# A change to a kernel

A Trainium2 kernel in raw Bass. Each change is traced through the code before it is run; then its result is given, and at the end why.

## The inputs

The reference program's inputs, by name, type and shape:

~~~text
x: float32 [2500, 512]
src: int32 [40000]
dst: int32 [40000]
edge_type_10: int32 [40000]
edge_weight: float32 [40000]
L0_gnn_Wq: float32 [2, 512, 512]
L0_gnn_bq: float32 [2, 512]
L0_gnn_Wk: float32 [2, 512, 512]
L0_gnn_bk: float32 [2, 512]
L0_gnn_Wv: float32 [2, 512, 512]
L0_gnn_bv: float32 [2, 512]
L0_gnn_Ws: float32 [2, 512, 512]
L0_gnn_bs: float32 [2, 512]
L0_gnn_W1: float32 [512, 1024]
L0_gnn_b1: float32 [1024]
L0_gnn_W2: float32 [1024, 512]
L0_gnn_b2: float32 [512]
L0_gnn_ln_g: float32 [512]
L0_gnn_ln_b: float32 [512]
~~~

## The kernel

This version passes the check below. Parts that the changes do not touch are left out, as marked.

~~~python
import concourse.bass as bass
from concourse import mybir
from contextlib import ExitStack
F32 = mybir.dt.float32
F32R = mybir.dt.float32r
U8 = mybir.dt.uint8
I32 = mybir.dt.int32
ALU = mybir.AluOpType
ACT = mybir.ActivationFunctionType
AX = mybir.AxisListType
P = 128
NODES, EDGES, C, HEADS, LAYERS = 2500, 40000, 512, 8, 2
HID = 2 * C
D = C // HEADS
KC = C // P
# ... lines 16 to 18 left out
TPS = 2
SE = TPS * P
EDGE_ROWS = -(-EDGES // SE)
STEPS = EDGE_ROWS + BLOCKS - 1
TILES = STEPS * TPS
STEP_GROUPS = 2
TABLE = STEP_GROUPS * P
CHUNKS = P // HEADS
CT = TILES // CHUNKS
SLOTS = CT * P
HALF = 8
BODY = 2 * HALF
# ... lines 31 to 36 stand in the diff
AGG = C + HEADS
DVE_HEADS2 = 5
XS = 4
LOCALS = 4
BIASES = 4
KEY_BIAS = slice(96, 98)
NONE = 255
OUTS = 3
SIDE = 3 * KC + 1
PER_STEP = -(-OUTS * SIDE // HALF)
# ... lines 47 to 49 left out
assert STEPS % BODY == 0 and TILES % CHUNKS == 0 and STEPS + HALF <= TABLE
# ... lines 51 to 54 left out
class Phase:
# ... lines 56 to 59 left out
    def ps(self, name, shape):
        return self.stack.enter_context(self.nc.psum_tensor(f"{self.tag}_{name}", shape, F32))
# ... lines 62 to 67 left out
def chain(eng, sem):
    count = [0]
    def link(ins):
        count[0] += 1
        ins.then_inc(sem, 1)
        eng.wait_ge(sem, count[0])
    return link
def eight_values(nc, engine, row, n, largest):
    return nc.values_load_multi_w_load_instructions(
        row[0:1, bass.ds(n, HALF)], engines=[engine], min_val=0, max_val=largest,
        skip_runtime_bounds_check_because="made on the chip as the number of a block, below BLOCKS for every step")[1]
def build_constants(nc, k):
    with ExitStack() as stack:
        ph = Phase(nc, stack, "const")
# ... lines 82 to 84 left out
        with nc.Block() as block:
# ... lines 86 to 90 left out
            def _(dve):
                link = chain(dve, steps)
                nc.vector.memset(k.ones[:], 1.0)
# ... lines 94 to 106 left out
def first_keys(nc, k):
    with ExitStack() as stack:
        ph = Phase(nc, stack, "keys0")
# ... lines 110 to 114 left out
        xt = ph.sb("xt", [P, XS, 2, KC, P], F32R)
        k_out = ph.sb("k_out", [P, KS, C])
        raw = ph.sb("raw", [P, 2, KC, C])
        flat_xt = lambda b, part: xt[:, b % XS, part].rearrange("p c n -> p (c n)")
        matrices = (k.Wk, k.Wq, k.Wv, k.Ws)
        split_at = (w_k, k.wq, k.w_v, k.w_skip)
        bias_rows = (k.bq, k.bv, k.bs)
        half = lambda i: slice(i * KC // 2, (i + 1) * KC // 2)
# ... lines 123 to 129 left out
        before, steps_before = ph.sb("before", [P, BLOCKS, BLOCKS]), ph.sb("steps_before", [P, BLOCKS, BLOCKS])
# ... lines 131 to 150 left out
        xt_ps = [ph.ps(f"xt_ps{i}", [P, C]) for i in range(2)]
        out_ps = [ph.ps(f"out_ps{i}", [P, C]) for i in range(2)]
        big = ph.ps("big", [P, 3 * STEP_GROUPS * TPS * P])
        small = ph.ps("small", [P, 512])
# ... lines 155 to 160 left out
        turned, hi_ready, lo_ready, product, out_done = (ph.sem(n) for n in ("turned", "hi_ready", "lo_ready", "product", "out_done"))
# ... lines 162 to 176 left out
        with nc.Block() as block:
            @block.sync
            def _(sp):
# ... lines 180 to 187 left out
                for b in range(BLOCKS):
# ... lines 189 to 191 left out
                    if b == 8:
                        sp.wait_ge(rows_split, 1)
                        for i in range(len(bias_rows)):
                            sp.dma_start(k.bias[32 * i + 1:32 * i + 2, :].bitcast(F32), rows_lo[32 * i:32 * i + 1, :].bitcast(F32)
# ... lines 196 to 200 left out
                    sp.dma_start(k.xt_d[b * P:(b + 1) * P, :], xt[:, b % XS].rearrange("p a c n -> p (a c n)").bitcast(F32)
# ... lines 202 to 220 left out
            def _(pool):
                pool.wait_ge(w_hi, 1)
                nc.gpsimd.tensor_tensor(k.wq[1][:], raw[:, 1], k.wq[0][:].bitcast(F32), ALU.subtract).then_inc(w_lo, 1)
# ... lines 224 to 234 left out
            def _(pe):
# ... lines 236 to 281 left out
                last.then_inc(product, 1)
                for b in range(1, BLOCKS):
# ... lines 284 to 288 left out
                    key_product(b, range(KC), True, True).then_inc(product, 1)
                    if b == 1:
                        pe.wait_ge(counted, 1)
                        nc.tensor.matmul(small[:, 0:BLOCKS + 1], k.ones[:], count[:], start=True, stop=True).then_inc(summed, 1)
# ... lines 293 to 299 left out
            def _(act):
                def load_x(b):
                    act.dma_start(x[:, b % XS, :], k.x[b * P:(b + 1) * P, :]).then_inc(x_in[b % XS], 16)
                def high_part(b):
                    act.wait_ge(turned, b + 1)
                    if b >= XS:
                        act.wait_ge(product, b - XS + 1)
                        act.wait_ge(xt_stored[b % XS], 16 * (b // XS))
                    nc.scalar.activation(flat_xt(b, 0), xt_ps[b % 2][:], ACT.Copy).then_inc(hi_ready, 1)
                def weight_high(i):
                    act.wait_ge(raw_in[i], 16)
                    nc.scalar.activation(split_at[i][0][:], raw[:, i % 2], ACT.Copy).then_inc(w_hi, 1)
# ... lines 312 to 325 left out
                for i in range(2):
                    act.wait_ge(k_raw_in[i], 16)
                    nc.scalar.activation(w_k[0][:, half(i)], raw[:, 0, half(i)], ACT.Copy).then_inc(k_hi, 1)
# ... lines 329 to 349 left out
            def _(dve):
# ... lines 351 to 353 left out
                def low_part(b):
                    dve.wait_ge(hi_ready, b + 1)
                    v.tensor_tensor(flat_xt(b, 1), xt_ps[b % 2][:], flat_xt(b, 0).bitcast(F32), ALU.subtract).then_inc(lo_ready, 1)
                def take_keys(b):
# ... lines 358 to 362 left out
                    dve.wait_ge(product, b + 1)
                    v.tensor_tensor(k_out[:, u, :], out_ps[b % 2][:], bias_k[:], ALU.add).then_inc(out_done, 1)
                def low_rows():
                    dve.wait_ge(rows_hi, 1)
                    for i in range(len(bias_rows)):
                        at = slice(32 * i, 32 * i + 1)
                        last = v.tensor_tensor(rows_lo[at, :], rows_raw[at, :], k.bias[at, :].bitcast(F32), ALU.subtract)
                    last.then_inc(rows_split, 1)
                def count_below(first, stop):
                    for b in range(first, stop):
                        last = v.tensor_scalar(below[:, b, :], dst_f[:], float(b * P), 0.0, ALU.is_lt, ALU.add,
                                               accum_out=count[:, b:b + 1])
                    return last
                def sizes():
# ... lines 377 to 381 left out
                    link(v.tensor_scalar(stop_row[:], start[:, 1:], float(SE - 1), None, ALU.add))
# ... lines 383 to 385 left out
                    link(v.tensor_tensor(n_steps[:], stop_row[:], first_row[:], ALU.subtract))
                    link(v.tensor_tensor(passed[:], start[:, 1:], start[:, 0:BLOCKS], ALU.is_gt))
                    link(v.tensor_tensor(n_steps[:], n_steps[:], passed[:], ALU.mult))
                def ranks():
                    link(v.scalar_tensor_tensor(rank[:], n_steps[:], float(P), numbers, ALU.mult, ALU.subtract))
                    link(v.tensor_tensor(before[:], rank[:].unsqueeze(1).to_broadcast([P, BLOCKS, BLOCKS]),
                                         rank[:].unsqueeze(2).to_broadcast([P, BLOCKS, BLOCKS]), ALU.is_gt))
                    link(v.tensor_tensor(steps_before[:], before[:], n_steps[:].unsqueeze(1).to_broadcast([P, BLOCKS, BLOCKS]),
                                         ALU.mult))
                    link(v.tensor_reduce(steps_start[:], steps_before[:], AX.X, ALU.add))
                    link(v.tensor_tensor(steps_end[:], steps_start[:], n_steps[:], ALU.add))
                def blocks_of_steps():
                    v.tensor_copy(of_block[:, 0, :], numbers)
                    v.tensor_reduce(of_block[:, 1, :], before[:], AX.X, ALU.add)
                    v.tensor_tensor(of_block[:, 2, :], first_row[:], steps_start[:], ALU.subtract)
                    link(v.tensor_scalar(of_block[:, 3, :], numbers, float(P), float(-BLOCKS * P), ALU.mult, ALU.add))
                    for g in range(STEP_GROUPS):
                        last = v.tensor_scalar(step_no[:, g:g + 1], k.iota_col[:], float(g * P), None, ALU.add)
# ... lines 404 to 408 left out
                    link(v.tensor_tensor(active[:], active[:], begun[:], ALU.mult))
                def rows_of_steps():
                    for g in range(STEP_GROUPS):
                        last = v.tensor_tensor(picked[:, g], active[:, g].unsqueeze(1).to_broadcast([P, 4, BLOCKS]), of_block[:],
                                               ALU.mult)
                    link(last)
                    link(v.tensor_reduce(of_step[:].rearrange("p g i -> p (g i)"),
                                         picked[:].rearrange("p g i b -> p (g i) b"), AX.X, ALU.add))
                    link(v.tensor_tensor(row_no[:], of_step[:, :, 2], step_no[:], ALU.add))
                    link(v.tensor_scalar(row_no[:], row_no[:], float(EDGE_ROWS - 1), 0.0, ALU.min, ALU.max))
                    v.tensor_copy(row_i[:], row_no[:]).then_inc(rows_known, 1)
                    v.tensor_scalar(block_lo[:], of_step[:, :, 3], float(BLOCKS * P), None, ALU.add).then_inc(lo_known, 1)
                def order_of_blocks():
                    places = of_block[:, 1, :].unsqueeze(1).to_broadcast([P, BLOCKS, BLOCKS])
                    link(v.tensor_tensor(before[:], places, numbers.unsqueeze(2).to_broadcast([P, BLOCKS, BLOCKS]), ALU.is_equal))
                    link(v.tensor_tensor(before[:], before[:], numbers.unsqueeze(1).to_broadcast([P, BLOCKS, BLOCKS]), ALU.mult))
                    link(v.tensor_reduce(order[:], before[:], AX.X, ALU.add))
                    v.tensor_copy(k.order_row[:], order[0:1, :])
                def own_edges():
                    dve.wait_ge(edges_cast, 1)
                    dve.wait_ge(lo_known, 1)
                    for g in range(STEP_GROUPS):
                        last = v.tensor_scalar(local[:, g, :], sdst_f[:, g, :], block_lo[:, g:g + 1], None, ALU.subtract)
                    link(last)
                    link(v.tensor_scalar(inside[:], local[:], 0.0, None, ALU.is_ge))
                    link(v.scalar_tensor_tensor(inside[:], local[:], float(P), inside[:], ALU.is_lt, ALU.mult))
                def only_own(out, of, none):
                    link(v.scalar_tensor_tensor(out[:], of[:], float(-none), inside[:], ALU.add, ALU.mult))
                    return v.tensor_scalar(out[:], out[:], float(none), None, ALU.add)
# ... lines 438 to 459 left out
                def scale_starts():
                    v.tensor_scalar(fresh[:, 1:SLOTS], fresh[:, 1:SLOTS], -BIG, None, ALU.mult).then_inc(fresh_known, 1)
                def link_chunks():
# ... lines 463 to 470 left out
                    v.tensor_tensor(k.link_f[:, :, a], goes_on[:, :, a], whole_chunk[:, :, b], ALU.mult)
                    v.tensor_tensor(k.link_b[:, :, b], goes_on[:, :, a], whole_chunk[:, :, a], ALU.mult)
                    v.tensor_copy(k.seed_b[:, :, b], goes_on[:, :, a])
                    link(v.tensor_copy(k.seed_f[:], goes_on[:]))
                    for t in (k.link_f, k.link_b, k.seed_f, k.seed_b):
                        v.tensor_scalar(t[:], t[:], -1.0, BIG, ALU.add, ALU.mult)
                def weight_low(i):
                    dve.wait_ge(w_hi, i)
                    v.tensor_tensor(split_at[i][1][:], raw[:, i % 2], split_at[i][0][:].bitcast(F32), ALU.subtract)
                def between(b):
# ... lines 481 to 483 left out
                    elif b == 3:
                        blocks_of_steps()
                        rows_of_steps()
                    elif b == 4:
                        order_of_blocks()
                    elif b == 5:
                        low_rows()
                    elif b in (7, 8):
                        weight_low(b - 5)
                    elif b == 9:
                        own_edges()
                    elif b == 10:
                        local_numbers()
                        edge_keys()
                    elif b == 12:
                        take_tables()
                        spread_keys()
                    elif b == 16:
                        mark_starts()
                    elif b == 17:
                        scale_starts()
                    elif b == BLOCKS - 1:
# ... lines 506 to 510 left out
                for i in range(2):
                    dve.wait_ge(k_hi, i + 1)
                    v.tensor_tensor(w_k[1][:, half(i)], raw[:, 0, half(i)], w_k[0][:, half(i)].bitcast(F32),
                                    ALU.subtract).then_inc(k_lo, 1)
# ... lines 515 to 522 left out
def side_product(nc, out, xt, w, bias, ones, c, n):
    if c == KC:
        return nc.tensor.matmul(out, ones, bias, start=False, stop=True)
    a, b = ((0, 0), (0, 1), (1, 0))[n]
    return nc.tensor.matmul(out, xt[:, a, c, :], w[b][:, c, :], start=c == 0 and n == 0, stop=False)
def gather_rows(nc, k, pool, table, rows, sources, index, held, first_index, wait_index, asked, arrived, rows_used):
# ... lines 529 to 534 left out
    def gather_half(half, turn, times):
        wait_index(half, turn, times)
        for s in range(HALF):
# ... lines 538 to 541 left out
            for t in range(TPS):
                at = bass.IndirectOffsetOnAxis(ap=index[:, turn, s * TPS + t:s * TPS + t + 1], axis=0)
                nc.gpsimd.indirect_dma_start(rows[:, slot, t, :], None, table, at).then_inc(arrived[slot], 16)
# ... lines 545 to 549 left out
def score(nc, k, layer):
    with ExitStack() as stack:
        ph = Phase(nc, stack, f"score{layer}")
# ... lines 553 to 556 left out
        rows = in_work(RING * TPS * C).rearrange("p (r t n) -> p r t n", t=TPS, n=C)
        prod = in_work(PRODS * TPS * C).rearrange("p (r t n) -> p r t n", t=TPS, n=C)
        index = in_work(2 * HALF * TPS).bitcast(I32).rearrange("p (q n) -> p q n", q=2)
        later = layer > 0
        if later:
            with ExitStack() as early:
                early.enter_context(nc.sbuf_tensor("score_pad", [P, BLOCKS * 2 * C - 2 * KC * C], F32))
                w_raw = early.enter_context(nc.sbuf_tensor("score_w_raw", [P, 2, KC, C], F32))
        q = ph.sb("q", [P, BLOCKS * 2 * C], F32R)
        hot = ph.sb("hot", [P, 2, PAIR], F32R)
# ... lines 567 to 574 stand in the diff
        asked = ph.sem("asked")
        local_in = [ph.sem(f"local_in{i}") for i in range(LOCALS)]
        squared, hot_ready, q_ready = ph.sem("squared"), ph.sem("hot_ready"), ph.sem("q_ready")
        multiplied, dve_summed = ph.sem("multiplied"), ph.sem("dve_summed")
        xt_in = [ph.sem("xt_in0"), ph.sem("xt_in1")]
        base_in = ph.sem("base_in")
        q_product, q_high, q_split = ph.sem("q_product"), ph.sem("q_high"), ph.sem("q_split")
        v_product, v_done, v_stored = ph.sem("v_product"), ph.sem("v_done"), ph.sem("v_stored")
        skip_product, skip_done, skip_stored = ph.sem("skip_product"), ph.sem("skip_done"), ph.sem("skip_stored")
        if later:
# ... lines 585 to 587 left out
        LOOPS = STEPS // BODY
        FULL = (BLOCKS - 1) // 2
        PAIRS = HALF // HOT_STEPS
        assert FULL * 2 + 1 == BLOCKS - 1 and LOOPS == FULL + 2
        with nc.Block() as block:
            @block.gpsimd
            def _(pool):
                gather_rows(nc, k, pool, k.k_d, rows, k.src_t[:].rearrange("p s t -> p (s t)"), index, 1, first_index,
                            lambda half, turn, times: pool.wait_ge(index_ready, half + 1), asked, k.k_in, [multiplied])
            @block.sync
            def _(sp):
# ... lines 599 to 601 left out
                def first_node(place):
                    return sp.snap(sp.value_load(k.order_row[0:1, bass.ds(place, 1)], min_val=0, max_val=BLOCKS - 1) * P)
                def load_xt(node, u):
                    sp.dma_start(xt[:, u].rearrange("p a c n -> p (a c n)").bitcast(F32), k.xt_d[bass.ds(node, P), :]
                                 ).then_inc(xt_in[u], 16)
                def load_base(node):
                    sp.dma_start(skip[:], k.x[bass.ds(node, P), :]).then_inc(base_in, 16)
                def store_skip(half, place):
                    node = first_node(place)
                    sp.wait_ge(skip_done, half + 1)
                    sp.dma_start(k.skip_d[layer][bass.ds(node, P), :], skip[:]).then_inc(skip_stored, 16)
# ... lines 613 to 616 left out
                def run_half(half, q, skip_before, place, next_place, now_base):
# ... lines 618 to 621 left out
                    if now_base:
                        node = first_node(place)
# ... lines 624 to 630 left out
                    if place is not None:
                        node = first_node(place)
                        sp.wait_ge(v_done, half + 2)
                        sp.dma_start(k.v_d[bass.ds(node, P), :], v_out[:]).then_inc(v_stored, 16)
# ... lines 635 to 653 left out
                sp.wait_ge(v_done, 2)
                sp.dma_start(k.v_d[bass.ds(node, P), :], v_out[:]).then_inc(v_stored, 16)
# ... lines 656 to 658 left out
                        half = 2 * it + q
                        run_half(half, q, half, half + 1, half + 2, True)
                h = 2 * FULL
                run_half(h, 0, h, h + 1, 0, True)
                run_half(h + 1, 1, h + 1, 0, None, True)
                locals_of(h + 2, (0,))
                store_skip(h + 2, 0)
                locals_of(h + 2, (1, 2, 3))
                sp.wait_ge(v_stored, 16 * (BLOCKS + 1))
                sp.wait_ge(skip_stored, 16 * BLOCKS)
# ... lines 669 to 689 stand in the diff
                    for h in range(2):
                        half = 2 * it + h
                        u = 1 - h
                        items = {"all": range(OUTS * SIDE), "rest": range(SIDE, OUTS * SIDE), None: ()}[sides[h]]
                        places = eight_values(nc, mybir.EngineType.PE, k.place_row, HALF * half, BLOCKS - 1)
                        for s in range(HALF):
                            n = BODY * it + HALF * h + s
                            place = places[s]
                            if s % HOT_STEPS == 0:
# ... lines 699 to 721 stand in the diff
                    body(it, ("all", "all"))
                body(FULL, ("all", "rest"))
# ... lines 724 to 734 stand in the diff
                    nc.vector.tensor_reduce(
# ... lines 736 to 749 stand in the diff
                dve.sem_inc(dve_summed, PRODS + RING)
                dve.sem_inc(v_stored, 16)
                dve.sem_inc(v_done, 1)
                dve.sem_inc(skip_done, 1)
                def weight_low(i):
                    dve.wait_ge(w_hi, i + 1)
                    nc.vector.tensor_tensor(split_at[i][1][:], w_raw[:, i], split_at[i][0][:].bitcast(F32), ALU.subtract
                                            ).then_inc(w_lo, 1)
                def body(it, sides, last, weights=False):
                    for h in range(2):
                        half = 2 * it + h
                        n = BODY * it + HALF * h
                        ends = last and h == 1
# ... lines 763 to 769 stand in the diff
                            if s > 0:
                                add_up(n + s - 1, before, s - 1)
# ... lines 772 to 782 stand in the diff
                with dve.Fori(1, FULL) as it:
                    body(it, ((True, True), (True, True)), False)
                body(FULL, ((True, True), (True, False)), False)
# ... lines 786 to 798 stand in the diff
                                         ).then_inc(squared, 1)
                    act.wait_ge(squared, pair + 1)
                    nc.scalar.activation(hot[:, slot, :], hot[:, slot, :].bitcast(F32), ACT.Relu, bias=k.ones[:, 0:1], scale=-1.0
                                         ).then_inc(hot_ready, 1)
                def weight_high(i):
# ... lines 804 to 810 stand in the diff
                def body(it, sides, weights=False, ends=False):
                    for s in range(BODY):
                        half = 2 * it + s // HALF
# ... lines 814 to 827 stand in the diff
                    body(it, ((True, True), (True, True)))
                body(FULL, ((True, True), (False, True)))
                body(FULL + 1, ((False, False), (False, False)), False, True)
        ph.give_back()
def soften_collect(nc, k, layer):
    more = layer + 1 < LAYERS
    with ExitStack() as stack:
        ph = Phase(nc, stack, f"coll{layer}")
        seeds = [ph.sb(f"seeds{i}", [1, HEADS, CHUNKS]) for i in range(2)]
        carry = [ph.sb(f"carry{i}", [1, HEADS, CHUNKS]) for i in range(2)]
        carry_ch = [ph.sb(f"carry_ch{i}", [1, CHUNKS, HEADS]) for i in range(2)]
        carry_col = ph.sb("carry_col", [P, 2])
        rows = ph.sb("rows", [P, V_RING, TPS, C])
        TURNS = 2 * V_RING // HALF
        index = ph.sb("index", [P, TURNS, HALF * TPS], I32)
        hot = ph.sb("hot", [P, HOTS, HOT_STEPS * TPS, P])
# ... lines 844 to 852 left out
        if more:
# ... lines 854 to 858 left out
            xt = ph.sb("xt", [P, 2, 2, KC, P], F32R)
            x, skip = ph.sb("x", [P, C]), ph.sb("skip", [P, C])
            k_out = ph.sb("k_out", [P, 2, C])
            flat_xt = lambda u, part: xt[:, u, part].rearrange("p c n -> p (c n)")
            half_rows = lambda i: slice(i * KC // 2, (i + 1) * KC // 2)
            matrices, split_at = (k.Wk, k.Wq), (w_k, k.wq)
            bias_rows = (k.bq, k.bv, k.bs, k.bk)
        banks = ph.ps("banks", [P, 8, 512])
# ... lines 867 to 886 left out
        if more:
# ... lines 888 to 891 left out
            hi_ready, lo_ready, product, k_taken = (ph.sem(n) for n in ("hi_ready", "lo_ready", "product", "k_taken"))
            xt_stored, k_stored = ([ph.sem(f"{n}{u}") for u in range(2)] for n in ("xt_stored", "k_stored"))
        LOOPS = STEPS // BODY
# ... lines 895 to 910 left out
        with nc.Block() as block:
            @block.gpsimd
            def _(pool):
                nc.gpsimd.tensor_copy(src_up[:], flip(k.src_t[:, 0:STEPS].rearrange("p s t -> p (s t)"))).then_inc(sources_turned, 1)
                pool.wait_ge(sources_turned, 1)
                gather_rows(nc, k, pool, k.v_d, rows, src_up[:], index, TURNS - 1, first_index,
                            lambda half, turn, times: pool.wait_ge(index_in[turn], 16 * (times + 1)), asked, k.v_in, [ev_dve, ev_act])
            @block.sync
            def _(sp):
# ... lines 920 to 931 left out
                def load_skip(j):
                    node = first_node(j)
                    wait_from(sp, x_ready, j)
                    sp.dma_start(skip[:], k.skip_d[layer][bass.ds(node, P), :]).then_inc(skip_in, 16)
                def store_xt(j, u):
                    node = first_node(j)
                    sp.wait_ge(lo_ready, j + 2)
                    sp.dma_start(k.xt_d[bass.ds(node, P), :], xt[:, u].rearrange("p a c n -> p (a c n)").bitcast(F32)
# ... lines 940 to 961 left out
                else:
# ... lines 963 to 971 left out
                    for i in range(BIASES):
                        for part, at in ((rows_hi, 32 * i), (rows_lo, 32 * i + 1)):
                            sp.dma_start(k.bias[at:at + 1, :].bitcast(F32), part[i:i + 1, :].bitcast(F32)).then_inc(rows_put, 16)
# ... lines 975 to 996 left out
            def _(pe):
# ... lines 998 to 1005 left out
                for i in range(2):
                    last = nc.tensor.matmul(cols[:, i:i + 1], carry_ch[i][:].rearrange("p c h -> p (c h)"),
                                            k.ones[0:1, 0:1], start=True, stop=True)
# ... lines 1009 to 1022 left out
                def key_product(j, u, items):
                    for i in items:
# ... lines 1025 to 1029 left out
                        if i == SIDE - 1:
                            last.then_inc(product, 1)
                def body(it, turns, products):
                    for s in range(BODY):
                        n = BODY * it + s
                        h = s // HALF
                        if s % HOT_STEPS == 0:
                            pe.wait_ge(hot_ready, BODY // HOT_STEPS * it + s // HOT_STEPS + 1)
                        step = pe.snap(n + (V_RING + 1))
                        pe.wait_ge(ev_dve, step)
                        pe.wait_ge(ev_act, step)
                        pe.wait_ge(added, step)
# ... lines 1042 to 1065 left out
            def _(dve):
# ... lines 1067 to 1098 left out
                for n in range(QUARTS + 1):
# ... lines 1100 to 1102 left out
                    if n > 0:
                        at = quarters[n - 1]
                        dve.wait_ge(max_known, n)
                        v.tensor_tensor(fwd[:, at], big[:, at], fwd[:, at], ALU.subtract).then_inc(less_max, 1)
# ... lines 1107 to 1114 left out
                def weigh(n, s, times, half):
                    if s % HALF == 0:
                        dve.wait_ge(e_placed, half + 1)
                    dve.wait_ge(k.v_in[s % V_RING], 16 * TPS * (gathered_before + times))
                    cut = DVE_HEADS2 * D
                    nc.vector.tensor_tensor(
# ... lines 1121 to 1123 left out
                        ALU.mult).then_inc(ev_dve, 1)
                def block_sums(node_block):
                    return k.work[:, bass.ds(node_block * AGG, AGG)]
                def add(n, s, own):
# ... lines 1128 to 1130 left out
                    nc.vector.tensor_tensor(at, at, sums[s % SUMS], ALU.add).then_inc(added, 1)
                def weight_low(m, i):
                    dve.wait_ge(w_hi, 2 * m + i + 1)
                    hi, lo = (part[:, half_rows(i)] for part in split_at[m])
                    v.tensor_tensor(lo, raw[:, i], hi.bitcast(F32), ALU.subtract).then_inc(w_lo, 1)
                def rows_low():
                    dve.wait_ge(rows_high, 1)
                    v.tensor_tensor(rows_lo[:], rows_raw[:], rows_hi[:].bitcast(F32), ALU.subtract).then_inc(rows_split, 1)
                def assemble(j, own, part):
                    sums_at, total = (block_sums(own)[:, at] for at in (slice(0, C), slice(C, AGG)))
                    if part == 0:
                        v.tensor_scalar(inv[:], total, 1e-16, None, ALU.add).then_inc(x_steps, 1)
                        dve.wait_ge(x_steps, 3 * j + 1)
                        v.reciprocal(inv[:], inv[:]).then_inc(x_steps, 1)
                    elif part == 1:
                        dve.wait_ge(x_steps, 3 * j + 2)
                        wait_from(dve, x_turned, j)
                        v.tensor_tensor(x[:].rearrange("p (h d) -> p h d", h=HEADS), sums_at.rearrange("p (h d) -> p h d", h=HEADS),
                                        inv[:].unsqueeze(2).to_broadcast([P, HEADS, D]), ALU.mult).then_inc(x_steps, 1)
                    else:
                        dve.wait_ge(x_steps, 3 * j + 3)
                        dve.wait_ge(skip_in, 16 * (j + 1))
                        v.tensor_tensor(x[:], x[:], skip[:], ALU.add).then_inc(x_ready, 1)
                def low_part(j, u):
                    dve.wait_ge(hi_ready, j + 1)
                    v.tensor_tensor(flat_xt(u, 1), xt_ps, flat_xt(u, 0).bitcast(F32), ALU.subtract).then_inc(lo_ready, 1)
# ... lines 1157 to 1218 left out
            def _(act):
# ... lines 1220 to 1222 left out
                for n in range(QUARTS + 1):
# ... lines 1224 to 1227 left out
                    if n > 0:
# ... lines 1229 to 1231 left out
                        nc.scalar.activation(e_up[:, g:g + m],
                                             back_bank(n - 1)[:, 0:m * P].rearrange("p (g c h) -> p g c h", g=m, h=HEADS),
                                             ACT.Copy).then_inc(e_known, 1)
# ... lines 1235 to 1237 left out
                def weight_high(m, i):
                    act.wait_ge(raw_in[i], 16 * (m + 1))
                    nc.scalar.activation(split_at[m][0][:, half_rows(i)], raw[:, i], ACT.Copy).then_inc(w_hi, 1)
                def rows_up():
                    act.wait_ge(rows_in, 16 * BIASES)
                    nc.scalar.activation(rows_hi[:], rows_raw[:], ACT.Copy).then_inc(rows_high, 1)
                def high_part(j, u, stored):
                    act.wait_ge(x_turned, j + 1)
                    wait_from(act, product, j - 1)
                    wait_from(act, xt_stored[u], stored)
                    nc.scalar.activation(flat_xt(u, 0), xt_ps, ACT.Copy).then_inc(hi_ready, 1)
                def take_k(j, u, stored):
                    act.wait_ge(product, j + 1)
                    wait_from(act, k_stored[u], stored)
                    nc.scalar.activation(k_out[:, u, :], out_ps[u], ACT.Copy).then_inc(k_taken, 1)
                def body(it, last, highs, takes, weights):
                    for s in range(BODY):
# ... lines 1255 to 1262 left out
                        for t in range(TPS):
                            for head in range(DVE_HEADS2, HEADS):
                                cut = slice(head * D, (head + 1) * D)
                                mult = nc.scalar.activation(ev[:, s % EVS, t, cut], rows[:, s % V_RING, t, cut], ACT.Copy,
                                                            scale=e_now[:, h, at * TPS + t, head:head + 1])
                        mult.then_inc(ev_act, 1)
# ... lines 1269 to 1302 left out
def finish(nc, k):
    GB = 4
    GROUPS = BLOCKS // GB
    GN = GB * P
    ZS = 4
    with ExitStack() as stack:
        ph = Phase(nc, stack, "mlp")
# ... lines 1310 to 1313 left out
        skip = ph.sb("skip", [P, GB, C])
# ... lines 1315 to 1348 left out
        with nc.Block() as block:
            @block.sync
            def _(sp):
                def load_skip(g):
                    if g > 0:
                        sp.wait_ge(skip_free, g)
                    rows = k.skip_d[LAYERS - 1][g * GN:(g + 1) * GN, :]
                    sp.dma_start(skip[:], rows.rearrange("(i p) c -> p i c", p=P)).then_inc(skip_in, 16)
                def load_enc(g):
                    if g > 0:
                        sp.wait_ge(enc_free, g)
                    rows = k.x[g * GN:(g + 1) * GN, :]
                    sp.dma_start(enc[:], rows.rearrange("(i p) c -> p i c", p=P)).then_inc(enc_in, 16)
                def store(b):
                    sp.wait_ge(out_ready, b + 1)
                    rows = min(P, NODES - b * P)
                    sp.dma_start(k.out[b * P:b * P + rows, :], z[0:rows, b % ZS, :]).then_inc(stored[b % ZS], 16)
# ... lines 1366 to 1390 left out
            def _(pool):
                def y_plus_b2(g):
                    for i in range(GB):
                        pool.wait_ge(turned, GB * g + i + 1)
                        nc.gpsimd.tensor_tensor(y[:, g % 2, i, :], y[:, g % 2, i, :], b2[:], ALU.add).then_inc(y_b2, 1)
                def h_low(g):
                    for f in range(FC):
                        pool.wait_ge(h_taken, 2 * (FC * g + f + 1))
                        nc.gpsimd.tensor_tensor(h_lo[:, f, :], h_all[:, f % 2, :], h_hi[:, f, :].bitcast(F32),
                                                ALU.subtract).then_inc(h_split, 1)
                def twice_enc(g):
                    pool.wait_ge(enc_in, 16 * (g + 1))
                    nc.gpsimd.tensor_tensor(enc[:], enc[:], enc[:], ALU.add).then_inc(enc_ready, 1)
                    pool.wait_ge(enc_ready, 2 * g + 1)
                    nc.gpsimd.tensor_tensor(enc[:], enc[:], shift[:].unsqueeze(1).to_broadcast([P, GB, C]),
                                            ALU.add).then_inc(enc_ready, 1)
                for i in (0, 1):
                    pool.wait_ge(w_hi, i + 1)
                    nc.gpsimd.tensor_tensor(split[i][1], raw[i], split[i][0].bitcast(F32), ALU.subtract).then_inc(w1_lo, 1)
# ... lines 1410 to 1420 left out
            def _(dve):
                v = nc.vector
                marks, roots = [0], [0]
                def mark(ins):
                    marks[0] += 1
                    ins.then_inc(steps, 1)
# ... lines 1427 to 1433 left out
                def first_norms(g):
# ... lines 1435 to 1459 left out
                    def shifts(i):
                        after(done[i])
                        v.scalar_tensor_tensor(y[:, par, i, :], y[:, par, i, :], y_scale[:, 1, i:i + 1], shift[:],
                                               ALU.mult, ALU.add).then_inc(y_ready, 1)
# ... lines 1464 to 1482 left out
                def y_low(g, i):
                    b = GB * g + i
                    dve.wait_ge(y_hi, b + 1)
                    v.tensor_tensor(yt_lo[:, :, i * P:(i + 1) * P], yt_ps[i % 2][:].rearrange("p (c n) -> p c n", c=KC),
                                    yt_hi[:, :, i * P:(i + 1) * P].bitcast(F32), ALU.subtract).then_inc(y_lo, 1)
# ... lines 1488 to 1493 left out
                def take(b):
# ... lines 1495 to 1498 left out
                    v.tensor_tensor(z[:, b % ZS, :], z_ps[b % 2][:], y[:, b // GB % 2, b % GB, :], ALU.add).then_inc(z_taken, 1)
# ... lines 1500 to 1503 left out
                def last_norms(pair):
# ... lines 1505 to 1521 left out
                    for n, b in enumerate(pair):
                        at = z[:, b % ZS, :]
                        v.tensor_scalar(at, at, z_mean_var[:, b % 2, 0:1], z_scale[:, 1, b % 2:b % 2 + 1],
                                        ALU.subtract, ALU.mult).then_inc(out_ready, 1)
                first_norms(0)
                for i in (2, 3):
                    dve.wait_ge(w_hi, i + 1)
                    v.tensor_tensor(split[i][1], raw[i], split[i][0].bitcast(F32), ALU.subtract).then_inc(w2_lo, 1)
# ... lines 1530 to 1552 left out
            def _(act):
                roots = [0]
                def root(scale, mean_var):
                    roots[0] += 1
                    act.wait_ge(var_known, roots[0])
                    nc.scalar.activation(scale[:, 0], mean_var[:, :, 1], ACT.Sqrt, bias=k.eps[:, 0:1]).then_inc(std_known, 1)
                def y_high(g, blocks):
                    for i in blocks:
                        act.wait_ge(turned, GB * g + i + 1)
                        nc.scalar.activation(yt_hi[:, :, i * P:(i + 1) * P], yt_ps[i % 2][:].rearrange("p (c n) -> p c n", c=KC),
                                             ACT.Copy).then_inc(y_hi, 1)
                def h_high(g, f):
# ... lines 1565 to 1568 left out
                    nc.scalar.activation(h_all[:, f % 2, :], h_ps[f % 2][:], ACT.Relu, bias=b1[:, f:f + 1]).then_inc(h_taken, 1)
                    nc.scalar.activation(h_hi[:, f, :], h_ps[f % 2][:], ACT.Relu, bias=b1[:, f:f + 1]).then_inc(h_taken, 1)
                def weight_high(i):
                    act.wait_ge(raw_in[i], 16)
                    nc.scalar.activation(split[i][0], raw[i], ACT.Copy).then_inc(w_hi, 1)
# ... lines 1574 to 1655 left out
def graph_attention(nc, x, src, dst, Wq, bq, Wk, bk, Wv, bv, Ws, bs, W1, b1, W2, b2, ln_g, ln_b, out):
# ... lines 1657 to 1661 left out
    k.skip_d = [nc.dram_tensor(f"skip_rows{layer}", [ROWS, C], F32).ap() for layer in range(LAYERS)]
# ... lines 1663 to 1665 left out
    with ExitStack() as stack:
        ph = Phase(nc, stack, "all")
        k.ident, k.iota_row, k.ones = (ph.sb(n, [P, P]) for n in ("ident", "iota_row", "ones"))
# ... lines 1669 to 1671 left out
        with ExitStack() as graph:
# ... lines 1673 to 1680 left out
            k.bias = gr.sb("bias", [P, C], F32R)
            k.k_in = [gr.sem(f"k_in{i}") for i in range(RING)]
# ... lines 1683 to 1715 left out
~~~

## The check

Each version is built for the chip and then run in the instruction-level simulator with its race detector on. The run must end, and the outputs must be finite and agree with the reference within bounds. A version can fail by a data race, a semaphore race, a deadlock, NaN or inf, wrong values, a read of memory that it has not written, or a refusal by the build. The simulator fills memory that was never written with NaN and refuses most reads of bytes that still belong to an earlier tile.

## Change 1, to the kernel above

~~~diff
--- before.py
+++ after.py
@@ -31,6 +31,7 @@
 LISTED = STEPS + HALF
 RING, V_RING = HALF, BODY
 PRODS = 2
+Q_SLOTS = 3
 EVS, SUMS = 4, 2
 HOT_STEPS, HOTS = 2, 4
 PAIR = HOT_STEPS * SE
@@ -567,8 +568,12 @@
         local = ph.sb("local", [P, LOCALS, PAIR], U8)
         v_out, skip = ph.sb("v_out", [P, C]), ph.sb("skip", [P, C])
         xt = ph.sb("xt", [P, 2, 2, KC, P], F32R)
-        q_ps = [ph.ps(f"q_ps{i}", [P, TPS, C]) for i in range(2)]
-        new_q, new_v, new_skip = (ph.ps(n, [P, C]) for n in ("new_q", "new_v", "new_skip"))
+        q_ps = [ph.ps(f"q_ps{i}", [P, TPS, C]) for i in range(Q_SLOTS)]
+        q_slots = [s % Q_SLOTS for s in range(BODY - 1)] + [1]
+        new = [ph.ps(f"new{i}", [P, C]) for i in range(2)]
+        new_q, new_v, new_skip = (lambda half, i=i: new[(half + i) % 2][:] for i in range(OUTS))
+        def steps_since(s):
+            return next(d for d in range(1, BODY + 1) if q_slots[(s - d) % BODY] == q_slots[s])
         q_at = lambda b, part: q[:, bass.ds(b * (2 * C) + part * C, C)]
         gathered_before = layer * STEPS // RING
         first_index, index_ready = ph.sem("first_index"), ph.sem("index_ready")
@@ -669,21 +674,23 @@
             @block.tensor
             def _(pe):
                 pe.sem_inc(q_ready, RING)
-                def product(item, u, half):
+                def product(item, u, half, h, rest):
                     which, i = item // SIDE, item % SIDE
                     c, n = (KC, 0) if i == SIDE - 1 else (i // 3, i % 3)
                     out, w, done = ((new_q, k.wq, q_product), (new_v, k.w_v, v_product), (new_skip, k.w_skip, skip_product))[which]
                     if i == 0:
                         if which == 0:
-                            pe.wait_ge(q_split, half + 1)
+                            pe.wait_ge(v_done, half + 1)
                         elif which == 1:
+                            pe.wait_ge(skip_done, half + 1)
+                        elif rest:
                             pe.wait_ge(v_done, half + 1)
                         else:
-                            pe.wait_ge(skip_done, half + 1)
+                            pe.wait_ge(q_split, half + 2)
                         if later and which > 0:
                             pe.wait_ge(w_lo, which)
                     at = slice(32 * which, 32 * which + 2)
-                    ins = side_product(nc, out[:], xt[:, u], w, k.bias[at, :], k.ones[at, :].bitcast(F32R), c, n)
+                    ins = side_product(nc, out(h), xt[:, u], w, k.bias[at, :], k.ones[at, :].bitcast(F32R), c, n)
                     if i == SIDE - 1:
                         ins.then_inc(done, 1)
                 def body(it, sides):
@@ -699,23 +706,23 @@
                                 pe.wait_ge(hot_ready, PAIRS * half + s // HOT_STEPS + 1)
                             if s == Q_BY and sides[h] == "all":
                                 pe.wait_ge(q_split, half + 2)
-                            pe.wait_ge(multiplied, n + RING - 1)
+                            pe.wait_ge(multiplied, n + (RING + 1 - min(steps_since(HALF * h + s), Q_SLOTS)))
                             parts = q[:, bass.ds(place * (2 * C), 2 * C)]
                             for t in range(TPS):
                                 e = (s % HOT_STEPS * TPS + t) * P
                                 for part in range(2):
-                                    last = nc.tensor.matmul(q_ps[s % 2][:, t, :], hot[:, s // HOT_STEPS % 2, e:e + P],
+                                    last = nc.tensor.matmul(q_ps[q_slots[HALF * h + s]][:, t, :], hot[:, s // HOT_STEPS % 2, e:e + P],
                                                             parts[:, part * C:(part + 1) * C], start=part == 0, stop=part == 1)
                             last.then_inc(q_ready, 1)
                             for i in range(s * PER_STEP, (s + 1) * PER_STEP):
-                                if i < len(items):
-                                    if i == 0:
+                                if i in items:
+                                    if i == items[0]:
                                         pe.wait_ge(xt_in[u], 16 * (it + h + 1))
-                                    product(items[i], u, half)
+                                    product(i, u, half, h, sides[h] == "rest")
                 pe.wait_ge(xt_in[0], 16)
                 for i in range(SIDE):
                     c, n = (KC, 0) if i == SIDE - 1 else (i // 3, i % 3)
-                    last = side_product(nc, new_q[:], xt[:, 0], k.wq, k.bias[0:2, :], k.ones[0:2, :].bitcast(F32R), c, n)
+                    last = side_product(nc, new_q(1), xt[:, 0], k.wq, k.bias[0:2, :], k.ones[0:2, :].bitcast(F32R), c, n)
                 last.then_inc(q_product, 1)
                 pe.wait_ge(q_split, 1)
                 with pe.Fori(0, FULL) as it:
@@ -724,11 +731,11 @@
                 body(FULL + 1, (None, None))
             @block.vector
             def _(dve):
-                def multiply(step, s, times):
+                def multiply(step, h, s, times):
                     dve.wait_ge(k.k_in[s % RING], 16 * TPS * (gathered_before + times))
                     dve.wait_ge(q_ready, step)
                     dve.wait_ge(dve_summed, step)
-                    nc.vector.tensor_tensor(prod[:, s % PRODS], q_ps[s % 2][:], rows[:, s % RING], ALU.mult
+                    nc.vector.tensor_tensor(prod[:, s % PRODS], q_ps[q_slots[HALF * h + s]][:], rows[:, s % RING], ALU.mult
                                             ).then_inc(multiplied, 1)
                 def add_up(n, step, s):
                     dve.wait_ge(multiplied, step)
@@ -736,14 +743,14 @@
                         k.edge[:, bass.ds(n * TPS, TPS), :],
                         prod[:, s % PRODS].rearrange("p t (h d) -> p t h d", d=D), AX.X, ALU.add
                     ).then_inc(dve_summed, 1)
-                def q_low(place):
+                def q_low(place, h):
                     dve.wait_ge(q_high, place + 1)
-                    nc.vector.tensor_tensor(q_at(place, 1), new_q[:], q_at(place, 0).bitcast(F32), ALU.subtract
+                    nc.vector.tensor_tensor(q_at(place, 1), new_q(h), q_at(place, 0).bitcast(F32), ALU.subtract
                                             ).then_inc(q_split, 1)
-                def take_skip(half):
+                def take_skip(half, h):
                     dve.wait_ge(skip_product, half)
                     dve.wait_ge(base_in, 16 * half)
-                    nc.vector.tensor_tensor(skip[:], new_skip[:], skip[:], ALU.add).then_inc(skip_done, 1)
+                    nc.vector.tensor_tensor(skip[:], new_skip(h), skip[:], ALU.add).then_inc(skip_done, 1)
                 sources = k.src_t[:].rearrange("p s t -> p (s t)")
                 dve.sem_inc(index_ready, 1)
                 dve.sem_inc(multiplied, RING)
@@ -763,7 +770,7 @@
                         step = None
                         for s in range(HALF):
                             before, step = step, dve.snap(n + (s + RING + 1))
-                            multiply(step, s, half + 1)
+                            multiply(step, h, s, half + 1)
                             if s == 0 and not ends:
                                 nc.vector.tensor_copy(index[:, 1 - h, :], sources[:, bass.ds((half + 1) * HALF * TPS, HALF * TPS)]
                                                       ).then_inc(index_ready, 1)
@@ -772,11 +779,11 @@
                             if weights and h == 0 and s == 1:
                                 weight_low(1)
                             if s == 1 and sides[h][0]:
-                                take_skip(half)
-                            if s == 4 and sides[h][1]:
-                                q_low(half + 1)
+                                take_skip(half, 1 - h)
+                            if s == 3 and sides[h][1]:
+                                q_low(half + 1, h)
                         add_up(n + HALF - 1, step, HALF - 1)
-                q_low(0)
+                q_low(0, 1)
                 if later:
                     weight_low(0)
                 body(0, ((False, True), (True, True)), False, later)
@@ -786,13 +793,13 @@
                 body(FULL + 1, ((True, False), (False, False)), True)
             @block.scalar
             def _(act):
-                def q_hi(place):
+                def q_hi(place, h):
                     act.wait_ge(q_product, place + 1)
-                    nc.scalar.activation(q_at(place, 0), new_q[:], ACT.Copy).then_inc(q_high, 1)
-                def take_v(half):
+                    nc.scalar.activation(q_at(place, 0), new_q(h), ACT.Copy).then_inc(q_high, 1)
+                def take_v(half, h):
                     act.wait_ge(v_product, half + 1)
                     act.wait_ge(v_stored, 16 * (half + 1))
-                    nc.scalar.activation(v_out[:], new_v[:], ACT.Copy).then_inc(v_done, 1)
+                    nc.scalar.activation(v_out[:], new_v(h), ACT.Copy).then_inc(v_done, 1)
                 def one_hot(pair, part, slot, times):
                     act.wait_ge(local_in[part], 16 * times)
                     nc.scalar.activation(hot[:, slot, :], local[:, part, :], ACT.Square, bias=k.iota_col[:, 0:1], scale=-1.0
@@ -804,7 +811,7 @@
                     act.wait_ge(w_raw_in[i], 16)
                     nc.scalar.activation(split_at[i][0][:], w_raw[:, i], ACT.Copy).then_inc(w_hi, 1)
                 one_hot(0, 0, 0, 1)
-                q_hi(0)
+                q_hi(0, 1)
                 one_hot(1, 1, 1, 1)
                 if later:
                     weight_high(0)
@@ -814,14 +821,14 @@
                         n = BODY * it + s
                         if s % HOT_STEPS == HOT_STEPS - 1 and not (ends and s >= BODY - 2 * HOT_STEPS + 1):
                             ahead = s % HALF // HOT_STEPS + 2
-                            act.wait_ge(multiplied, n + RING + 1)
+                            act.wait_ge(q_ready, n + RING + 1)
                             one_hot(PAIRS * half + ahead, ahead % LOCALS, ahead % 2, half + ahead // LOCALS + 1)
                         if weights and s == 0:
                             weight_high(1)
-                        if s % HALF == 3 and sides[s // HALF][0]:
-                            q_hi(half + 1)
-                        if s % HALF == 6 and sides[s // HALF][1]:
-                            take_v(half)
+                        if s % HALF == 2 and sides[s // HALF][0]:
+                            q_hi(half + 1, s // HALF)
+                        if s % HALF == 5 and sides[s // HALF][1]:
+                            take_v(half, s // HALF)
                 if later:
                     body(0, ((True, True), (True, True)), True)
                 with act.Fori(1 if later else 0, FULL) as it:
~~~

### Trace

1. Hunks in order.
 - New constant `Q_SLOTS = 3`.
 - PSUM in `score`: `q_ps` grows from two tiles to three; `new_q/new_v/new_skip` become lambdas over two tiles `new0`, `new1`; new helpers `q_slots`, `steps_since`.
 - PE `product`: new waits on `v_done`, `skip_done`, `q_split`.
 - PE `body`: the `multiplied` threshold, the slot, the item test `i in items`, the prologue target `new_q(1)`.
 - DVE: `multiply`, `q_low` and `take_skip` take a half parity; `q_low` moves from s=4 to s=3.
 - ACT: `q_hi` moves from s=3 to s=2, `take_v` from 6 to 5; the wait before `one_hot` turns from `multiplied` to `q_ready`.

2. Constants: `CHUNKS` and `BODY` are 16, and the node blocks are 20 (2500/128 rounded up). `EDGE_ROWS` is 157, `STEPS` 176, `LOOPS` 11, `FULL` 9, which meets `LOOPS == FULL + 2`. `SIDE` is 13 and `PER_STEP` is 5.

3. PSUM space. `q_ps` is [P, 2, 512] fp32 = 4096 bytes, two banks; three make 12288. The two `new` tiles make 4096. The sum is 16384 bytes, exactly 8 banks. Could a kernel-wide PSUM tensor stand beside them? `banks = ph.ps("banks", [P, 8, 512])` in `soften_collect` takes the whole PSUM, so nothing outside a phase holds any. The printed score allocations fit exactly.

4. Slots. `q_slots` for s=0..15 is 0,1,2,0,1,2,0,1,2,0,1,2,0,1,2,1. `steps_since`: s=0 finds s=12, d=4; s=1 finds s=15, d=2; s=2 finds s=14, d=4; s=15 finds s=13, d=2; all others 3. After the cap these are 3, 2, 3, 2, 3.

5. Is the PE threshold right? `dve.sem_inc(multiplied, RING)` gives 8, and step m raises it to 9+m. Reuse at step n of the slot of step n-d needs 9+n-d, which is `n + (RING + 1 - d)`. At n=16 (s=0) the wait is 22, so step 13 is done; the last use of slot 0 was step 12. At n=17 the wait is 24, step 15 done, slot 1. At n=15 it is 22, step 13 done, while DVE may still read step 14 in slot 2, other banks. At n=0 it is 6, met by 8. `multiply` indexes with the same `q_slots[HALF * h + s]`, so the reader follows the writer.

6. Product banks. `new_q(h)` is new[h], `new_v(h)` is new[1-h], `new_skip(h)` is new[h]. The prologue q uses new1; half 0 uses 0,1,0; half 1 uses 1,0,1; half 2 uses 0,1,0. Products strictly alternate, so each must wait for the reader of the product two earlier.

7. q of half m reuses the bank of v of half m-1. The wait is `v_done, half + 1`. `v_done` starts at 1 and `take_v(m-1)` brings it to m+1. Exact. In half 0 the initial 1 suffices, and new0 is unused so far. ACT cannot supply that first 1, since `take_v(0)` needs a product that PE makes after this wait; the wait has one possible source.

8. v of half m reuses the bank of skip of half m-1. DVE `take_skip(m)` at s=1 brings `skip_done` to m+1; the wait is `half + 1`. In half 0 the previous holder is the prologue q in new1, read by `q_hi(0, 1)` and `q_low(0, 1)`; `pe.wait_ge(q_split, 1)` before the loop closes that.

9. Skip of half m reuses the bank of q of half m. `q_low(half + 1, h)` raises `q_split` to m+2, and it waited for `q_high`, so both readers are covered by `q_split, half + 2`. In half 19 ("rest") there is no q; the previous holder is v of half 18, and `v_done, half + 1` = 20 is reached by `take_v(18)`. Exact.

10. Items. For "all", q is items 0 to 12 (s=0..2), v 13 to 25 (s=2..5), skip 26 to 38 (s=5..7). For "rest", `range(13, 39)` with `i in items` puts v in s=2..5 and skip in s=5..7, all 26 issued; `i == items[0]` is item 13, where `xt_in[0]` is awaited for 176. For `None` the tuple is empty and `items[0]` is never evaluated.

11. Can these waits form a cycle? PE s=0 needs `take_v` of the previous half, which ACT issues after its s=5 one-hot; that one-hot needs PE step 5, whose `q_ready` increment precedes the side items. PE s=2 item 13 needs DVE `take_skip` at s=1, which needs PE step 1, the earlier skip product and the base. PE s=5 item 26 needs `q_low` after multiply 3, hence PE step 3 and ACT `q_hi`, hence item 12 at PE s=2. Pair 3 for PE s=6 comes from ACT s=3, after `q_hi`. Every arrow points backward.

12. The base and local loads run on SP, whose waits are partly in lines left out. The printed tail has `locals_of(h + 2, (0,))`, then `store_skip`, which needs only DVE s=1 of the same half. Printed lines show no dependency on a later product.

13. `Q_BY` is left out. PE waits there for `q_split, half + 2`; DVE now gives that at s=3 rather than s=4, so a working `Q_BY` has more room. Dropping `q_split, half + 1` from item 0 leaves no gap for reads of q, since the previous "all" half waits for that very value at `Q_BY`.

14. ACT's new wait: is `q_ready >= n + RING + 1` enough to overwrite `hot`? At odd s, `ahead = s//2 + 2` has the same slot parity as the pair of steps s-1 and s. `pe.sem_inc(q_ready, RING)` gives 8, and step n's last matmul gives n+9. The Trainium skill says MATMULs complete in program order, so every read of that slot is over; DVE never reads `hot`. Closed.

15. Reader parities. `take_skip(half, 1 - h)` reads the previous half's skip bank: half 20, h=0, gives `new_skip(1)` = new1, where half 19 wrote. `take_v(19, 1)` reads new0, where `new_v(1)` wrote. `q_hi(half + 1, s // HALF)` and `q_low(half + 1, h)` read new[h]. All match `out(h)`.

16. Bank conflicts and accumulation. The skill says two engines on one bank and quadrant collide, and that a starting matmul clears its whole bank's bits. Each `new` tile fills one bank, each t of `q_ps` another, and every group is complete before its bank restarts. ACT and DVE reads of new_q are ordered by `q_high`.

17. Layer 1's `w_raw` overlays q blocks 16 to 19. `q_hi(16)` follows a half-15 `q_product`, and PE passed `w_lo, which` for 1 and 2 in half 0, after both `weight_low` reads. This order survives the loss of ACT's wait on `multiplied`.

18. The riskiest new access is skip overwriting the q bank inside one half; `pe.wait_ge(q_split, half + 2)` closes it, with the "rest" branch handled apart. No fault was found; the remaining doubt is in unseen SP lines. The forecast is a pass.

Verdict before the run: it passes the check (chance of passing: 88 in 100).

### Result

The version passed the check. It also gave the right result on a Trainium2 chip.

## Why change 1 passed

A near version deadlocked:

~~~text
DeadlockException: Deadlock detected!
simulate(): machine quiescent with 15 timeline(s) still parked — deadlock:
  Core 0: DVE waits for PE, PE waits for DVE.
  The program has branches, so an instruction said to be still to come may never run.
  Core 0: DVE is stuck at I-3556 (EventSemaphore, just before kernel.py:738): score0_q_ready (Sem135) is 161 and must be >= 162. PE I-2589 (Matmult, kernel.py:714) would add 1, but comes 10 instructions after I-2568, where PE is stuck; 22 more instructions would add to it.
[cut]
~~~

From that version to this one:

~~~diff
--- before.py
+++ after.py
@@ -716,8 +716,8 @@
                             last.then_inc(q_ready, 1)
                             for i in range(s * PER_STEP, (s + 1) * PER_STEP):
-                                if i < len(items):
-                                    if i == 0:
+                                if i in items:
+                                    if i == items[0]:
                                         pe.wait_ge(xt_in[u], 16 * (it + h + 1))
-                                    product(items[i], u, half, h, sides[h] == "rest")
+                                    product(i, u, half, h, sides[h] == "rest")
                 pe.wait_ge(xt_in[0], 16)
                 for i in range(SIDE):
~~~

The easiest place to break is half 19, the "rest" half. With two shared `new` tiles, v must wait for the reader of the previous skip product: `pe.wait_ge(skip_done, half + 1)`, here 20. `skip_done` starts at 1, and only `take_skip(19)` brings it to 20. DVE issues that at s=1, after multiplying step 153, so PE must reach step 153 first.

`if i in items:` keeps that order: item 13 falls in the range 10 to 14 and is issued at s=2, after step 153's matmuls.

The near version counted from the start of the list, `if i < len(items):` with `product(items[i], ...)`, so item 13 came at s=0. Step 152 leaves `q_ready` at 8+153 = 161. DVE's multiply of step 153 waits for 152+1+9 = 162, exactly the message's numbers. PE, parked at I-2568 on `skip_done`, has I-2589, which would supply the next increment, still ahead of it. DVE in turn cannot reach `take_skip`.

The rule comes from the code: a wait placed in an engine's stream must be met by work that needs nothing later in that stream. The printed message does not name PE's semaphore, but it says that PE waits for DVE, and the only other DVE semaphore awaited there, `multiplied` at 159 for step 153, already stands at 161 after step 152.

The trace in hindsight. The forecast was right. Step 11 decided it: "PE s=2 item 13 needs DVE `take_skip` at s=1, which needs PE step 1". Step 10 had placed "rest" correctly, v in s=2..5 and skip in s=5..7, and steps 7 to 9 gave the bank thresholds, which recount exactly. Step 6 is false in one place: "Products strictly alternate" does not hold at half 19, where no q is made, so skip of half 18 and v of half 19 follow each other in new0, and the holder to wait for is not the product two earlier; steps 8 and 9 still give the right waits there. The trace did not say that packing the "rest" items from s=0 would close a cycle; the near run supplies that. Steps 12 and 13 rested on left-out lines, the SP waits and `Q_BY`; the pass settles that neither blocks this version in the simulator. The correct result on the chip agrees.

To carry over. When products come to share PSUM tiles and so gain waits on another engine's reader, check for each loop variant, shortened item lists included, that the step where the wait is issued comes after every matmul which that reader's engine must consume first.
